# A change to a kernel

A Trainium2 kernel in raw Bass for eight cores. Each change is traced through the code before it is run; then its result is given, and at the end why.

## The inputs

The reference program's inputs, by name, type and shape, before any split over the cores:

~~~text
x: float32 [4, 512, 512]
ctx_1024: float32 [4, 512, 256]
L0_xattn_in_proj_w: float32 [512, 256]
L0_xattn_conv_w: float32 [512, 4]
L0_xattn_conv_b: float32 [512]
L0_xattn_x_proj_w: float32 [48, 512]
L0_xattn_dt_proj_w: float32 [512, 16]
L0_xattn_dt_proj_b: float32 [512]
L0_xattn_A_log: float32 [512, 16]
L0_xattn_D: float32 [512]
L0_ffn_lut: float32 [16]
L0_ffn_gate_idx: int32 [1376, 512]
L0_ffn_up_idx: int32 [1376, 512]
L0_ffn_down_idx: int32 [512, 1376]
~~~

## The kernel

This version passes the check below. Parts that the changes do not touch are left out, as marked.

~~~python
from contextlib import ExitStack
import concourse.bass as bass
import concourse.mybir as mybir
ALU = mybir.AluOpType
ACT = mybir.ActivationFunctionType
AX = mybir.AxisListType
F32 = mybir.dt.float32
F16 = mybir.dt.float16
I32 = mybir.dt.int32
I16 = mybir.dt.int16
P = 128
EPS = 1e-5
INTER = 1376
CORES = 8
def mamba_ffn(nc, ctx_t, x_gate, x_own, win_t, conv_w, conv_b, xproj_t, dt_t, dt_b, a_log, d_skip, lut_rep, shape_c,
              idx_gu, idx_dn, out):
    DM, L = ctx_t.shape
    DI = win_t.shape[1]
    DS = a_log.shape[1]
    DR = dt_t.shape[0]
    KC = conv_w.shape[1]
    NX = xproj_t.shape[1]
    TO, HID = x_own.shape
    ET, KM, TT, ST = DI // P, DM // P, TO // P, HID // P
    OWN = L - TO
    NLUT = 16
    NPAIR = NLUT // 2
    HALF = P // 2
    KG = HID // HALF
    JT = -(-INTER // P)
    NH = 2 * JT
    JD = 5
    NS = NH + JD
    TREE = JT - JD
    GRP = 2
    NGRP = DS // GRP
    DEC_RING = 3
    FAR, EVEN = 2, 6
    HSLOTS = 4
    YSLOTS = 3
    RING = 4
    ACT_LINES = (5, 3, 1, 6, 2, 4, 0)
    LINES = len(ACT_LINES)
    PLANES = NLUT // 2
    def rows(j):
        return min(P, INTER - j * P)
    def width(s):
        return KG * rows(s // 2) if s < NH else 2 * HID
    def gu_col(s):
        return sum(width(t) for t in range(s))
    def units(s):
        return [(c, min(512, width(s) - c)) for c in range(0, width(s), 512)]
    def unit_no(s):
        return sum(len(units(t)) for t in range(s))
    b_d = nc.dram_tensor("b_scratch", [DS, L], F32, kind="Internal").ap()
    ctx = ExitStack()
    with ctx:
        def sem(name):
            return ctx.enter_context(nc.semaphore(name))
        def sb(name, shape, dt=F32, stack=ctx):
            return stack.enter_context(nc.sbuf_tensor(name, shape, dt))
        bank = [ctx.enter_context(nc.psum_tensor(f"bank{i}", [P, 512], F32)) for i in range(8)]
        w_gu = sb("w_gu", [P, 2 * KG * INTER], F16)
        idx_d = sb("idx_d", [P, TREE, HID], I16)
        delta = sb("delta", [P, ET, L])
        du = sb("du", [P, ET, L])
        x1 = sb("x1", [P, TT, HID])
        gz = sb("gz", [P, TT, DI])
        acc_d = sb("acc_d", [P, TT, DI])
        z_t = sb("z_t", [P, TT, DI])
        ct = sb("ct", [P, TT, DS])
        neg_a = sb("neg_a", [P, ET, DS])
        cw = sb("cw", [P, ET, KC])
        vec = sb("vec", [P, 3, ET])
        halves = sb("halves", [P, 2 * ET])
# ... lines 76 to 87 left out
        sc = sb("sc", [P, 8])
        out_scale, tanh_scale = sc[:, 0:1], sc[:, 1:2]
        half = sb("half", [P, ST])
        stats = sb("stats", [P, ST, 6])
# ... lines 92 to 95 left out
        nsc = sb("nsc", [P, 3, TT])
        zn = x1[:].rearrange("p a (b t) -> p (a b) t", t=TO)
        z_tanh = z_t[:].rearrange("p a (b t) -> p (a b) t", t=TO)
        with ExitStack() as before:
            xpad = sb("xpad", [P, ET, L + KC - 1], stack=before)
            conv_diag = sb("conv_diag", [P, 2, KC, P], stack=before)
            warm = sb("warm", [P, 512], F16, stack=before)
            d_diag = sb("d_diag", [P, ET, P], stack=before)
            u_sb = sb("u_sb", [P, ET, L], stack=before)
            v_half = sb("v_half", [P, ET, L], stack=before)
            v_tanh = sb("v_tanh", [P, ET, L], stack=before)
            xg_sb = sb("xg_sb", [P, ST, HID], stack=before)
            xproj_sb = sb("xproj_sb", [P, ET, NX], stack=before)
            dt_sb = sb("dt_sb", [DR, DI], stack=before)
            xdbl = sb("xdbl", [NX, L], stack=before)
            sb("pad", [P, 564], stack=before)
            ctx_sb = sb("ctx_sb", [P, KM, L], stack=before)
            win_sb = sb("win_sb", [P, KM, DI], stack=before)
        with ExitStack() as scanning:
            sb("under_wd", [P, JD * HID], stack=scanning)
            y_part = sb("y_part", [P, YSLOTS, TT, DI], stack=scanning)
            assert TREE * HID == YSLOTS * TT * DI
            h = sb("h", [P, HSLOTS, ET, L], stack=scanning)
            b_rows = sb("b_rows", [P, 2, GRP, L], stack=scanning)
        wd = sb("wd", [P, JT, 2, HID], F16)
        wd_hi, wd_lo = wd[:, :, 0, :], wd[:, :, 1, :]
        pair = sb("pair", [P, 2, NPAIR, HID])
        bit0 = sb("bit0", [P, 2, HID], I16)
        bits = sb("bits", [P, 3, HID], I16)
        sb("rest", [P, HSLOTS * ET * L + 2 * GRP * L - 2 * NPAIR * HID - 5 * HID // 2])
        with ExitStack() as decoding:
            plane = sb("plane", [P, PLANES, 2 * KG * P], F16, stack=decoding)
            idx_in = sb("idx_in", [P, 2, KG * P], I32, stack=decoding)
            idx_s = sb("idx_s", [P, 2, 2 * KG * P], I16, stack=decoding)
        xn = sb("xn", [P, TT, KG, 2, HALF])
        xt_hi = sb("xt_hi", [P, KG, TO], F16)
        xt_lo = sb("xt_lo", [P, KG, TO], F16)
        g_tanh = sb("g_tanh", [P, RING, TO])
        q_gate = sb("q_gate", [P, RING, TO])
        h_hi = sb("h_hi", [P, JT, TO], F16)
        sb("under_planes", [P, PLANES * KG * P - TT * HID * 2 - KG * TO - 2 * RING * TO - JT * TO // 2])
        out_sb = sb("out_sb", [P, TT, HID])
        h_lo = sb("h_lo", [P, JT, TO], F16)
        names = """warm_ready cw_loaded cb_loaded vec_loaded consts_loaded lut_loaded xg_loaded proj_loaded
            x_loaded
            idxd_loaded half_ready halves_ready proj_half pad_zero setup_act diag_ready skip_diag lut_step table_ready xp_ready xpad_ready v_ready
            vh_ready u_ready xdbl_ready xdbl_copied dt_ready abs_ready relu_ready exp_ready w_ready t_ready ln_ready
            lnt_ready delta_ready du_ready ctt_ready ct_ready ud_ready ud_copied zstat zpow zn_ready ztanh_ready
            gz_ready gzt_ready gz_copied b_stored idx_cast planes_ready plane_free unit_ready unit_copied db_done dec_done scan_done
            ht_ready yp_ready y_even y_odd merged accd_done x1_ready fin_stat npow xn_ready xnt_ready xhi_ready
            xlo_ready
            bit0_ready masks_ready pairs_act line_seven picked level wdhi_ready wdlo_ready gu_ready tanh_ready q_ready
            hs_ready hhi_ready hlo_ready dn_ready out_ready out_stored""".split()
        S = {name: sem(name) for name in names}
        idx_loaded = [sem(f"idx_loaded{i}") for i in range(2)]
        in_loaded = [sem(f"in_loaded{k}") for k in range(KM)]
        conv_step = [sem(f"conv_step{i}") for i in range(2)]
        b_loaded = [sem(f"b_loaded{i}") for i in range(2)]
        block = ctx.enter_context(nc.Block())
        DEC_BANK = (0, 1, 2)
        CONV_BANK = (7, 3, 4, 5)
        CONV_PE = 2
        XP_ORDER = (2, 0, 3, 1)
        U_ORDER = (2, 3, 0, 1)
        V_COUNT = {2: 1, 3: 2, 0: 4, 1: 6}
        WARM = 9
        WARM_TURN = 8
        GU_BANK = (7, 0, 1, 2)
        OUT_BANK = (3, 4)
        TURN_BANK = (3, 4)
        DECAY_BANK = (5, 6, 7)
        IN_SCAN = 2
        TILES = (2,) * 10 + (1,) * 5 + (0,)
        SCAN_STEPS = [IN_SCAN + sum(TILES[:n]) for n in range(DS + 1)]
        assert SCAN_STEPS[DS] == NS and all(TILES[:DS - 1])
        def group(s):
            return sum(s >= SCAN_STEPS[n] for n in range(DS))
        def offset(s):
            g = group(s)
            return sum(width(t) for t in range(SCAN_STEPS[g - 1] if g else 0, s))
        def planes_through(g):
            return PLANES * (IN_SCAN + g)
        GATES = ((0,), (1, 2), (3, 4), (5,), (6, 7), (8, 9), (10,))
        assert len(GATES) == TREE + 1 and [j for g in GATES for j in g] == list(range(JT))
        def idx_count(s):
            return sum(16 if t < NH else 32 for t in range(s % 2, s + 1, 2))
        def decay_bank(n, et):
            return bank[DECAY_BANK[(n * ET + et) % DEC_RING]]
        @block.sync
        def _(sp):
            def load_idx(s):
                if s >= 2:
                    sp.wait_ge(S["idx_cast"], s - 1)
                if s < NH:
                    w = width(s)
                    sp.dma_start(idx_in[:, s % 2, 0:w], idx_gu[:, gu_col(s):gu_col(s) + w])\
                        .then_inc(idx_loaded[s % 2], 16)
                else:
                    j = s - NH
                    for side in range(2):
                        sp.dma_start(idx_in[side * HALF:(side + 1) * HALF, s % 2, :].rearrange("p (a h) -> p a h", a=2),
                                     idx_dn[:, j * HID:(j + 1) * HID].rearrange("(a p) h -> p a h", a=2))\
                            .then_inc(idx_loaded[s % 2], 16)
            for k in range(KM):
                sp.dma_start(ctx_sb[:, k, :], ctx_t[k * P:(k + 1) * P, :]).then_inc(in_loaded[k], 16)
                sp.dma_start(win_sb[:, k, :], win_t[k * P:(k + 1) * P, :]).then_inc(in_loaded[k], 16)
            sp.dma_start(xproj_sb[:], xproj_t.rearrange("(t p) k -> p t k", p=P)).then_inc(S["proj_loaded"], 16)
            sp.dma_start(dt_sb[:], dt_t).then_inc(S["proj_loaded"], 16)
            sp.wait_ge(in_loaded[KM - 1], 32)
            load_idx(0)
            sp.dma_start(xg_sb[:], x_gate.rearrange("(s p) h -> p s h", p=P)).then_inc(S["xg_loaded"], 16)
            load_idx(1)
            load_idx(2)
            sp.wait_ge(S["xdbl_copied"], 2)
            sp.dma_start(b_d, xdbl[DR:DR + DS, :]).then_inc(S["b_stored"], 16)
            sp.wait_ge(S["b_stored"], 16)
            sp.wait_ge(S["xp_ready"], ET)
            for g in range(NGRP):
                if g >= 2:
                    for s in range(SCAN_STEPS[(g - 2) * GRP], SCAN_STEPS[(g - 1) * GRP]):
                        if s + 2 < NS:
                            load_idx(s + 2)
                    sp.wait_ge(S["db_done"], (g - 1) * GRP)
                sp.dma_start(b_rows[:, g % 2], b_d[g * GRP:(g + 1) * GRP, :].partition_broadcast(P))\
                    .then_inc(b_loaded[g % 2], 16)
                if g == 1:
                    load_idx(3)
            for s in range(SCAN_STEPS[DS - 2 * GRP], NS - 2):
                load_idx(s + 2)
            sp.wait_ge(S["idx_cast"], NS)
            sp.dma_start(out_sb[:], x_own.rearrange("(c p) h -> p c h", p=P)).then_inc(S["x_loaded"], 16)
            sp.wait_ge(S["out_ready"], 2)
            sp.dma_start(out[0:P, :], out_sb[:, 0, :]).then_inc(S["out_stored"], 16)
            for c in range(2):
                cols = slice(c * (HID // 2), (c + 1) * (HID // 2))
                sp.wait_ge(S["out_ready"], 3 + c)
                sp.dma_start(out[P:TO, cols], out_sb[:, 1, cols]).then_inc(S["out_stored"], 16)
            sp.wait_ge(S["out_stored"], 3 * 16)
        @block.gpsimd
        def _(pool):
            pool.memset(half[:], -0.5).then_inc(S["half_ready"], 1)
            for et in range(ET):
                pool.memset(xpad[:, et, 0:KC - 1], 0.0).then_inc(S["pad_zero"], 1)
            pool.wait_ge(S["cb_loaded"], 16)
            pool.tensor_scalar(cb_half, vec[:, 0, :], 0.5, 1.0, ALU.mult, ALU.mult).then_inc(S["halves_ready"], 1)
            pool.wait_ge(S["proj_loaded"], 32)
            pool.tensor_scalar(xproj_sb[:], xproj_sb[:], 0.5, 1.0, ALU.mult, ALU.mult).then_inc(S["proj_half"], 1)
            pool.wait_ge(S["vec_loaded"], 48)
            pool.tensor_scalar(d_half, vec[:, 2, :], 0.5, 1.0, ALU.mult, ALU.mult).then_inc(S["halves_ready"], 1)
            pool.wait_ge(S["consts_loaded"], 16)
            pool.wait_ge(S["halves_ready"], 2)
            for et in range(ET):
                pool.tensor_scalar(d_diag[:, et, :], ident, d_half[:, et:et + 1], 1.0, ALU.mult, ALU.mult)\
                    .then_inc(S["skip_diag"], 1)
            pool.wait_ge(S["zstat"], ST + 3)
            pool.wait_ge(S["half_ready"], 1)
            pool.tensor_tensor(zsc[:, 2, :], zsc[:, 0, :], half[:], ALU.pow).then_inc(S["zpow"], 1)
            pool.wait_ge(S["zpow"], 1)
            pool.tensor_scalar(zsc[:, 3, :], zsc[:, 2, :], 0.5, 1.0, ALU.mult, ALU.mult).then_inc(S["zpow"], 1)
            pool.wait_ge(S["zpow"], 2)
            for st in range(ST):
                pool.tensor_scalar(zn[:, st, :], xg_sb[:, st, 0:TO], zsc[:, 1, st:st + 1], zsc[:, 3, st:st + 1],
                                   ALU.add, ALU.mult).then_inc(S["zn_ready"], 1)
            pool.dma_start(idx_d[:], idx_dn[:, JD * HID:].rearrange("p (j h) -> p j h", j=TREE)).then_inc(S["idxd_loaded"], 16)
            def state(n):
                g = n // GRP
                if n == 1:
                    pool.wait_ge(S["db_done"], 1)
                else:
                    pool.wait_ge(S["planes_ready"], planes_through(n - 1))
                if n % GRP == 0:
                    pool.wait_ge(b_loaded[g % 2], 16 * (g // 2 + 1))
                if n >= HSLOTS:
                    pool.wait_ge(S["ht_ready"], (n - HSLOTS + 1) * TT)
                pool.tensor_tensor(h[:, n % HSLOTS], du[:],
                                   b_rows[:, g % 2, n % GRP:n % GRP + 1, :].to_broadcast([P, ET, L]),
                                   ALU.mult).then_inc(S["db_done"], 1)
            def add(n):
                pool.wait_ge(S["yp_ready"], (n + 1) * TT)
                if n == 0:
                    pool.wait_ge(S["ud_copied"], TT)
                if n % 2 == 0:
                    if n >= 2:
                        pool.wait_ge(S["y_even"], 16 * (n // 2))
                    pool.dma_start(acc_d[:], y_part[:, n % YSLOTS], accum_op=ALU.add).then_inc(S["y_even"], 16)
                else:
                    if n >= 5:
                        pool.wait_ge(S["y_odd"], 16 * ((n - 3) // 2))
                    pool.dma_start(z_t[:], y_part[:, n % YSLOTS], accum_op=ALU.add).then_inc(S["y_odd"], 16)
            def merge():
                pool.wait_ge(S["yp_ready"], (DS - 1) * TT)
                pool.wait_ge(S["planes_ready"], planes_through(DS - 1))
                pool.wait_ge(S["y_odd"], 16 * (DS // 2 - 2))
                pool.tensor_tensor(z_t[:], z_t[:], y_part[:, (DS - 2) % YSLOTS], ALU.add).then_inc(S["merged"], 1)
                pool.wait_ge(S["merged"], 1)
                pool.wait_ge(S["y_even"], 16 * (DS // 2 - 1))
                pool.tensor_tensor(acc_d[:], acc_d[:], z_t[:], ALU.add).then_inc(S["merged"], 1)
            pool.wait_ge(S["zn_ready"], ST)
            for n in range(1, DS):
                if n == DS - 1:
                    add(n - 2)
                state(n)
                if 2 <= n < DS - 1 and n != 3:
                    add(n - 2)
            merge()
# ... lines 301 to 304 left out
            def low_down(j):
                pool.wait_ge(S["wdhi_ready"], j + 1)
                pool.tensor_tensor(wd_lo[:, JD + j, :], pair[:, j % 2, 0, :], wd_hi[:, JD + j, :], ALU.subtract)\
                    .then_inc(S["wdlo_ready"], 1)
# ... lines 309 to 311 left out
        def _(act):
# ... lines 313 to 316 left out
            with nc.allow_non_contiguous_dma(reason="512 numbers each"):
                act.dma_start(vec[:, 0, :], conv_b.rearrange("(t p) -> p t", p=P)).then_inc(S["cb_loaded"], 16)
                act.wait_ge(in_loaded[KM - 1], 32)
                act.dma_start(vec[:, 1, :], dt_b.rearrange("(t p) -> p t", p=P)).then_inc(S["vec_loaded"], 16)
                act.dma_start(vec[:, 2, :], d_skip.rearrange("(t p) -> p t", p=P)).then_inc(S["vec_loaded"], 16)
            act.dma_start(neg_a[:], a_log.rearrange("(t p) n -> p t n", p=P)).then_inc(S["vec_loaded"], 16)
            def copy_unit(s, i):
                c, w = units(s)[i]
                k = unit_no(s) + i
                act.wait_ge(S["unit_ready"], k + 1)
                if s < NH:
                    act.copy(w_gu[:, gu_col(s) + c:gu_col(s) + c + w], bank[DEC_BANK[k % 3]][:, 0:w])\
                        .then_inc(S["unit_copied"], 1)
                else:
                    r = slice(i * HALF, (i + 1) * HALF)
                    act.copy(wd_hi[r, s - NH, :], bank[DEC_BANK[k % 3]][0:HALF, :])
                    act.copy(wd_lo[r, s - NH, :], bank[DEC_BANK[k % 3]][HALF:P, :]).then_inc(S["unit_copied"], 1)
            def copy_units(s):
                for i in range(len(units(s))):
                    copy_unit(s, i)
            def cast(s):
                act.wait_ge(idx_loaded[s % 2], idx_count(s))
                w, g, c = width(s), group(s), offset(s)
                if g >= 2:
                    act.wait_ge(S["planes_ready"], planes_through(g - 2))
                act.activation(idx_s[:, g % 2, c:c + w], idx_in[:, s % 2, 0:w], ACT.Identity, bias=below)\
                    .then_inc(S["idx_cast"], 1)
            def decay(r):
                n, et = r // ET, r % ET
                if r >= DEC_RING:
                    act.wait_ge(S["scan_done"], r - DEC_RING + 1)
                if n == 0:
                    act.wait_ge(S["delta_ready"], et + 1)
                act.activation(decay_bank(n, et)[:], delta[:, et, :], ACT.Exp,
                               scale=neg_a[:, et, n:n + 1]).then_inc(S["dec_done"], 1)
            def weigh(n):
# ... lines 353 to 355 left out
                if n == 1:
                    act.wait_ge(S["gz_ready"], 1)
                    part = z_t
                else:
                    part = y_part[:, n % YSLOTS]
                if m >= 0 and m % 2 == 0:
                    act.wait_ge(S["y_even"], 16 * (m // 2 + 1))
                if m >= 3 and m % 2 == 1:
                    act.wait_ge(S["y_odd"], 16 * ((m - 1) // 2))
                for tt in range(TT):
                    act.wait_ge(S["ht_ready"], n * TT + tt + 1)
                    act.mul(part[:, tt, :], bank[TURN_BANK[tt]][:], ct[:, tt, n:n + 1]).then_inc(S["yp_ready"], 1)
            for i, et in enumerate(XP_ORDER):
                act.wait_ge(S["xp_ready"], i + 1)
                act.copy(xpad[:, et, KC - 1:], bank[3 + et][:]).then_inc(S["xpad_ready"], 1)
            act.wait_ge(S["consts_loaded"], 16)
            act.wait_ge(S["halves_ready"], 1)
            for i, et in enumerate(U_ORDER):
                if et < CONV_PE:
                    act.wait_ge(S["v_ready"], et + 1)
                    act.activation(delta[:, et, :], bank[CONV_BANK[et]][:], ACT.Identity, bias=vec[:, 0, et:et + 1])\
                        .then_inc(S["vh_ready"], 1)
                    act.activation(v_tanh[:, et, :], bank[CONV_BANK[et]][:], ACT.Tanh, scale=0.5,
                                   bias=cb_half[:, et:et + 1]).then_inc(S["vh_ready"], 1)
                else:
                    act.wait_ge(conv_step[et - CONV_PE], KC)
                    act.activation(v_tanh[:, et, :], delta[:, et, :], ACT.Tanh, scale=0.5).then_inc(S["vh_ready"], 1)
                if i == 0:
# ... lines 384 to 390 left out
            for et in range(ET):
                act.wait_ge(S["dt_ready"], et + 1)
                act.wait_ge(S["u_ready"], U_ORDER.index(et) + 1)
                act.activation(v_half[:, et, :], bank[CONV_BANK[et]][:], ACT.Abs, bias=vec[:, 1, et:et + 1])\
                    .then_inc(S["abs_ready"], 1)
                act.activation(delta[:, et, :], bank[CONV_BANK[et]][:], ACT.Relu, bias=vec[:, 1, et:et + 1])\
                    .then_inc(S["relu_ready"], 1)
                act.wait_ge(S["abs_ready"], et + 1)
# ... lines 399 to 416 left out
            for n in range(DS):
                for r in range(n * ET + DEC_RING, (n + 1) * ET):
                    decay(r)
                if n and TILES[n] == 1:
                    cast(SCAN_STEPS[n])
                if n:
                    own = range(SCAN_STEPS[n - 1], SCAN_STEPS[n])
                    for s in own:
                        for k in range(len(units(s))):
                            if (s, k) != (own[0], 0):
                                copy_unit(s, k)
                            if (s, k) == (own[0], 1) and TILES[n] == 2:
                                cast(SCAN_STEPS[n] + 1)
                if n == 0:
# ... lines 431 to 446 left out
            def line(j, k):
                if j >= 2 and k == 6:
                    act.wait_ge(S["picked"], 2 * (j - 1))
                if j >= 2 and k == 4:
                    act.wait_ge(S["level"], j - 1)
                if j >= 2 and k == 0:
                    act.wait_ge(S["wdlo_ready"], j - 1)
                act.activation(pair[:, j % 2, k, :], bit0[:, j % 2, :], ACT.Identity, scale=lut_d[:, k:k + 1],
                               bias=lut_all[:, 2 * k:2 * k + 1]).then_inc(S["pairs_act"], 1)
            def high_down(j):
                act.wait_ge(S["level"], j + 1)
                if j == 0:
                    act.wait_ge(S["scan_done"], DS * ET)
                    act.wait_ge(S["merged"], 2)
                act.copy(wd_hi[:, JD + j, :], pair[:, j % 2, 0, :]).then_inc(S["wdhi_ready"], 1)
            def gate(j):
                r = rows(j)
                act.wait_ge(S["gu_ready"], j + 1)
                if j >= RING:
                    act.wait_ge(S["q_ready"], j - RING + 1)
                act.activation(g_tanh[0:r, j % RING, :], bank[GU_BANK[j % 4]][0:r, 0:TO], ACT.Tanh,
                               scale=tanh_scale[0:r, :]).then_inc(S["tanh_ready"], 1)
            def high_h(j):
                r = rows(j)
                act.wait_ge(S["hs_ready"], j + 1)
                act.copy(h_hi[0:r, j, :], q_gate[0:r, j % RING, :]).then_inc(S["hhi_ready"], 1)
# ... lines 473 to 503 left out
        def _(dve):
            dve.memset(warm[:], 0.0).then_inc(S["warm_ready"], 1)
            dve.wait_ge(S["consts_loaded"], 16)
            dve.wait_ge(S["cw_loaded"], 16)
            dve.tensor_tensor(conv_diag[:].rearrange("p e k c -> p (e k) c"),
                              ident.unsqueeze(1).broadcast_to([P, CONV_PE * KC, P]),
                              cw[:, 0:CONV_PE, :].rearrange("p e k -> p (e k)").unsqueeze(2)
                              .broadcast_to([P, CONV_PE * KC, P]), ALU.mult).then_inc(S["diag_ready"], 1)
            step = S["lut_step"]
            dve.wait_ge(S["lut_loaded"], 16)
            dve.tensor_reduce(sc[:, 2:3], lut_in[:, NLUT // 2:], AX.X, ALU.max, apply_absolute_value=True)\
                .then_inc(step, 1)
            dve.wait_ge(step, 1)
# ... lines 517 to 529 left out
            dve.wait_ge(step, 7)
            dve.tensor_scalar(out_scale, sc[:, 4:5], lut_i[:, 0:1].bitcast(F32), 2.0 ** -5, ALU.mult, ALU.mult)\
                .then_inc(step, 1)
            twos = lut_all.rearrange("p (j two) -> p j two", two=2)
# ... lines 534 to 544 left out
            def planes(g, first, last, qs=range(PLANES)):
                w = sum(width(s) for s in range(first, last))
                c = offset(first)
                dve.wait_ge(S["idx_cast"], last)
                for q in qs:
                    if g and q + 1 < PLANES:
                        dve.wait_ge(S["plane_free"], (PLANES - 1) * (g - 1) + q + 1)
                    elif g:
                        dve.wait_ge(S["unit_ready"], unit_no(SCAN_STEPS[g - 1]))
                    dve.tensor_scalar(plane[:, q, c:c + w], idx_s[:, g % 2, c:c + w], float(q), None,
                                      ALU.is_equal).then_inc(S["planes_ready"], 1)
            def take(i):
                et = U_ORDER[i]
                dve.wait_ge(S["vh_ready"], V_COUNT[et])
                dve.scalar_tensor_tensor(u_sb[:, et, :], v_tanh[:, et, :], 1.0, delta[:, et, :],
                                         ALU.add, ALU.mult).then_inc(S["u_ready"], 1)
            dve.wait_ge(S["pad_zero"], ET)
            dve.wait_ge(S["cb_loaded"], 16)
            for et in range(CONV_PE, ET):
                dve.wait_ge(S["xpad_ready"], XP_ORDER.index(et) + 1)
                dve.tensor_scalar(delta[:, et, :], xpad[:, et, 0:L], cw[:, et, 0:1], vec[:, 0, et:et + 1],
                                  ALU.mult, ALU.add).then_inc(conv_step[et - CONV_PE], 1)
                for k in range(1, KC):
                    dve.wait_ge(conv_step[et - CONV_PE], k)
                    dve.scalar_tensor_tensor(delta[:, et, :], xpad[:, et, k:k + L], cw[:, et, k:k + 1],
                                             delta[:, et, :], ALU.mult, ALU.add).then_inc(conv_step[et - CONV_PE], 1)
            take(0)
            take(1)
# ... lines 573 to 587 left out
            def rounding(et):
                dve.wait_ge(S["w_ready"], et + 1)
                dve.scalar_tensor_tensor(v_tanh[:, et, :], v_tanh[:, et, :], 1.0, v_half[:, et, :],
                                         ALU.subtract, ALU.subtract).then_inc(S["t_ready"], 1)
            def finish_delta(et):
                dve.wait_ge(S["t_ready"], et + 1)
                dve.wait_ge(S["relu_ready"], et + 1)
                dve.tensor_tensor(delta[:, et, :], delta[:, et, :], v_tanh[:, et, :], ALU.subtract)\
                    .then_inc(S["lnt_ready"], 1)
                dve.wait_ge(S["ln_ready"], et + 1)
                dve.wait_ge(S["lnt_ready"], et + 1)
                dve.tensor_tensor(delta[:, et, :], delta[:, et, :], du[:, et, :], ALU.add)\
                    .then_inc(S["delta_ready"], 1)
            def delta_u(et):
                dve.wait_ge(S["delta_ready"], et + 1)
                dve.scalar_tensor_tensor(du[:, et, :], delta[:, et, :], 0.5, u_sb[:, et, :],
                                         ALU.mult, ALU.mult).then_inc(S["du_ready"], 1)
# ... lines 605 to 617 left out
            def scans(n):
                dve.wait_ge(S["db_done"], n + 1)
                for et in range(ET):
                    dve.wait_ge(S["dec_done"], n * ET + et + 1)
                    dve.tensor_tensor_scan(h[:, n % HSLOTS, et, :], decay_bank(n, et)[:],
                                           h[:, n % HSLOTS, et, :], 0.0, ALU.mult, ALU.add).then_inc(S["scan_done"], 1)
# ... lines 624 to 630 left out
            def lowest_bit(j):
                if j == 0:
                    dve.wait_ge(S["idxd_loaded"], 16)
                    dve.wait_ge(S["db_done"], DS)
                if j >= 2:
                    dve.wait_ge(S["pairs_act"], (j - 1) * LINES)
                    dve.wait_ge(S["line_seven"], j - 1)
                dve.tensor_scalar(bit0[:, j % 2, :], idx_d[:, j, :], 1, None, ALU.bitwise_and)\
                    .then_inc(S["bit0_ready"], 1)
            def line_seven(j):
                dve.wait_ge(S["bit0_ready"], j + 1)
                if j < 2:
                    dve.wait_ge(S["ht_ready"], (DS - 2 + 2 * j) * TT)
                else:
                    dve.wait_ge(S["picked"], 2 * (j - 2) + 1)
                dve.tensor_scalar(pair[:, j % 2, NPAIR - 1, :], bit0[:, j % 2, :], lut_d[:, NPAIR - 1:NPAIR],
                                  lut_all[:, NLUT - 2:NLUT - 1], ALU.mult, ALU.add).then_inc(S["line_seven"], 1)
            def mask(j, i):
                if j >= 1:
                    if i < 2:
                        dve.wait_ge(S["picked"], 2 * (j - 1) + i + 1)
                    else:
                        dve.wait_ge(S["level"], j)
                dve.tensor_scalar(bits[:, i, :], idx_d[:, j, :], 2 << i, None, ALU.bitwise_and)\
                    .then_inc(S["masks_ready"], 1)
            def select(j, i):
                k = NPAIR >> (i + 1)
                dst = pair[:, j % 2].rearrange("p (k two r) w -> p k two r w", two=2, r=1 << i)
                if i == 0:
                    dve.wait_ge(S["pairs_act"], (j + 1) * LINES)
                    dve.wait_ge(S["line_seven"], j + 1)
                else:
                    dve.wait_ge(S["picked"], 2 * j + i)
                dve.wait_ge(S["masks_ready"], 3 * j + i + 1)
                dve.copy_predicated(dst[:, :, 0, 0, :], bits[:, i:i + 1, :].to_broadcast([P, k, HID]),
                                    dst[:, :, 1, 0, :]).then_inc(S["level"] if i == 2 else S["picked"], 1)
                if i == 0 and j:
                    for k in GATES[j - 1]:
                        low_h(k)
                if i == 0 and j + 2 < TREE:
                    if j:
                        lowest_bit(j + 2)
                    line_seven(j + 2)
                if i and j + 1 < TREE:
                    mask(j + 1, i - 1)
                if i == 2 and j + 1 < TREE:
                    mask(j + 1, 2)
            def gate(j):
                r = rows(j)
                dve.wait_ge(S["tanh_ready"], j + 1)
                if j >= RING:
                    dve.wait_ge(S["hlo_ready"], j - RING + 1)
                dve.scalar_tensor_tensor(q_gate[0:r, j % RING, :], g_tanh[0:r, j % RING, :], 1.0,
                                         bank[GU_BANK[j % 4]][0:r, 0:TO], ALU.add, ALU.mult).then_inc(S["q_ready"], 1)
                dve.wait_ge(S["q_ready"], j + 1)
                dve.scalar_tensor_tensor(q_gate[0:r, j % RING, :], bank[GU_BANK[j % 4]][0:r, TO:2 * TO], 2.0 ** -42,
                                         q_gate[0:r, j % RING, :], ALU.mult, ALU.mult).then_inc(S["hs_ready"], 1)
            def low_h(j):
                r = rows(j)
                dve.wait_ge(S["hhi_ready"], j + 1)
                dve.tensor_tensor(h_lo[0:r, j, :], q_gate[0:r, j % RING, :], h_hi[0:r, j, :], ALU.subtract)\
                    .then_inc(S["hlo_ready"], 1)
# ... lines 693 to 697 left out
            for tt in range(TT):
                step = 6 * tt
                dve.wait_ge(S["ht_ready"], (DS - 1) * TT + tt + 1)
                dve.scalar_tensor_tensor(acc_d[:, tt, :], bank[TURN_BANK[tt]][:], ct[:, tt, DS - 1:DS],
                                         acc_d[:, tt, :], ALU.mult, ALU.add).then_inc(S["accd_done"], 1)
                dve.wait_ge(S["accd_done"], tt + 1)
                dve.tensor_tensor(x1[:, tt], acc_d[:, tt], gz[:, tt], ALU.mult).then_inc(S["fin_stat"], 1)
                dve.wait_ge(S["fin_stat"], step + 1)
                dve.tensor_tensor(x1[:, tt], x1[:, tt], out_sb[:, tt], ALU.add).then_inc(S["fin_stat"], 1)
                dve.wait_ge(S["fin_stat"], step + 2)
                dve.bn_stats(stats2[:, tt, :], x1[:, tt, :]).then_inc(S["fin_stat"], 1)
                dve.wait_ge(S["fin_stat"], step + 3)
                dve.bn_aggr(mv2[:, tt, :], stats2[:, tt, :]).then_inc(S["fin_stat"], 1)
                dve.wait_ge(S["fin_stat"], step + 4)
                dve.tensor_scalar(nsc[:, 0, tt:tt + 1], mv2[:, tt, 1:2], EPS, 2.0 ** -16, ALU.add, ALU.mult)\
                    .then_inc(S["fin_stat"], 1)
                dve.tensor_scalar(nsc[:, 1, tt:tt + 1], mv2[:, tt, 0:1], -1.0, None, ALU.mult)\
                    .then_inc(S["fin_stat"], 1)
                if tt == 0:
                    lowest_bit(1)
            dve.wait_ge(S["unit_ready"], unit_no(NS))
            for tt in range(TT):
                dve.wait_ge(S["npow"], tt + 1)
                dve.tensor_scalar(xn[:, tt], x1[:, tt].rearrange("p (g w) -> p g w", w=HALF).unsqueeze(2)
                                  .broadcast_to([P, KG, 2, HALF]), nsc[:, 1, tt:tt + 1], nsc[:, 2, tt:tt + 1],
                                  ALU.add, ALU.mult).then_inc(S["xn_ready"], 1)
                if tt == 0:
                    for i in range(3):
                        mask(0, i)
                    line_seven(0)
            line_seven(1)
            lowest_bit(2)
            for g in range(KG // 2):
                dve.wait_ge(S["xhi_ready"], g + 1)
                dve.tensor_tensor(xt_lo[:, 2 * g:2 * g + 2, :], bank[3 + g][:].rearrange("p (a t) -> p a t", t=TO),
                                  xt_hi[:, 2 * g:2 * g + 2, :], ALU.subtract).then_inc(S["xlo_ready"], 1)
            for j in range(TREE):
                for i in range(3):
                    select(j, i)
                for i in GATES[j]:
                    gate(i)
            for i in GATES[TREE - 1]:
                low_h(i)
            for i in GATES[TREE]:
                gate(i)
                low_h(i)
            for c in range(2 * TT):
                tt, cols = c // 2, slice((c % 2) * (HID // 2), (c % 2 + 1) * (HID // 2))
                dve.wait_ge(S["dn_ready"], tt + 1)
                dve.scalar_tensor_tensor(out_sb[:, tt, cols], bank[OUT_BANK[tt]][:, cols], out_scale, x1[:, tt, cols],
                                         ALU.mult, ALU.add).then_inc(S["out_ready"], 1)
        @block.tensor
        def _(pe):
            def decode(s):
                g, c0 = group(s), offset(s)
                for i, (c, w) in enumerate(units(s)):
                    k = unit_no(s) + i
                    last = s + 1 == SCAN_STEPS[g] and i + 1 == len(units(s))
                    if k >= 3:
                        pe.wait_ge(S["unit_copied"], k - 2)
                    for q in range(PLANES):
                        if i == 0 and g and s == SCAN_STEPS[g - 1]:
                            pe.wait_ge(S["planes_ready"], planes_through(g - 1) + q + 1)
                        if i == 0 and g == 0:
                            pe.wait_ge(S["planes_ready"], s * PLANES + q + 1)
                        if s == 0 and i == 0:
                            pe.wait_ge(S["table_ready"], 1)
                        m = pe.matmul(bank[DEC_BANK[k % 3]][:, 0:w], table[:, q, :], plane[:, q, c0 + c:c0 + c + w],
                                      start=(q == 0), stop=(q == PLANES - 1))
                        if last and q + 1 < PLANES:
                            m.then_inc(S["plane_free"], 1)
                    m.then_inc(S["unit_ready"], 1)
            pe.wait_ge(S["warm_ready"], 1)
            for _ in range(WARM):
                pe.matmul(bank[0][:], warm[:, 0:P], warm[:], start=True, stop=True)
            for k in range(KM):
                pe.wait_ge(in_loaded[k], 32)
                for et in XP_ORDER:
                    m = pe.matmul(bank[3 + et][:], win_sb[:, k, et * P:(et + 1) * P], ctx_sb[:, k, :],
                                  start=(k == 0), stop=(k == KM - 1))
                    if k == KM - 1:
                        m.then_inc(S["xp_ready"], 1)
            pe.wait_ge(S["pad_zero"], ET)
            for et in range(CONV_PE):
                pe.wait_ge(S["diag_ready"], 1)
                pe.wait_ge(S["xpad_ready"], XP_ORDER.index(et) + 1)
                for k in range(KC):
                    m = pe.matmul(bank[CONV_BANK[et]][:], conv_diag[:, et, k, :], xpad[:, et, k:k + L],
                                  start=(k == 0), stop=(k == KC - 1))
                m.then_inc(S["v_ready"], 1)
            pe.wait_ge(S["proj_loaded"], 32)
            pe.wait_ge(S["proj_half"], 1)
            pe.wait_ge(S["xpad_ready"], ET)
            for i, et in enumerate(U_ORDER):
                pe.wait_ge(S["u_ready"], i + 1)
                m = pe.matmul(bank[6][0:NX, :], xproj_sb[:, et, :], u_sb[:, et, :],
                              start=(i == 0), stop=(i == ET - 1))
            m.then_inc(S["xdbl_ready"], 1)
            pe.wait_ge(S["xdbl_copied"], 2)
            for et in range(ET):
                if et < CONV_PE:
                    pe.wait_ge(S["vh_ready"], V_COUNT[et])
                pe.matmul(bank[CONV_BANK[et]][:], dt_sb[:, et * P:(et + 1) * P], xdbl[0:DR, :],
                          start=True, stop=True).then_inc(S["dt_ready"], 1)
            for tt in range(TT):
                m = pe.transpose(bank[6][:, tt * NX:(tt + 1) * NX], xdbl[:, OWN + tt * P:OWN + (tt + 1) * P],
                                 ident[0:NX, 0:NX])
            m.then_inc(S["ctt_ready"], 1)
            decode(0)
            pe.wait_ge(S["skip_diag"], ET)
            pe.wait_ge(S["u_ready"], ET)
            pe.wait_ge(S["relu_ready"], ET)
            for tt in range(TT):
                for et in range(ET):
                    m = pe.matmul(bank[TURN_BANK[tt]][:, et * P:(et + 1) * P], u_sb[:, et, OWN + tt * P:OWN + (tt + 1) * P],
                                  d_diag[:, et, :], start=True, stop=True)
                m.then_inc(S["ud_ready"], 1)
            decode(1)
            def turn_gate(tt):
                pe.wait_ge(S["gz_ready"], 1)
                pe.wait_ge(S["yp_ready"], tt + 1)
                for st in range(ST):
                    m = pe.transpose(bank[TURN_BANK[tt]][:, st * P:(st + 1) * P], zn[:, st, tt * P:(tt + 1) * P], ident)
                m.then_inc(S["gzt_ready"], 1)
            def turn(n):
                for tt in range(TT):
                    if n == 0:
                        pe.wait_ge(S["ud_copied"], tt + 1)
                    elif n == 1:
                        pe.wait_ge(S["gz_copied"], tt + 1)
                    else:
                        pe.wait_ge(S["yp_ready"], (n - 1) * TT + tt + 1)
                    for et in range(ET):
                        if tt == 0:
                            pe.wait_ge(S["scan_done"], n * ET + et + 1)
                        m = pe.transpose(bank[TURN_BANK[tt]][:, et * P:(et + 1) * P],
                                         h[:, n % HSLOTS, et, OWN + tt * P:OWN + (tt + 1) * P], ident)
                    m.then_inc(S["ht_ready"], 1)
            for n in range(DS):
                turn(n)
                for s in range(SCAN_STEPS[n], SCAN_STEPS[n + 1]):
                    decode(s)
                if n == 0:
                    for tt in range(TT):
                        turn_gate(tt)
            pe.wait_ge(S["accd_done"], TT)
            for _ in range(WARM_TURN):
                pe.matmul(bank[GU_BANK[0]][:], table[:, 0, :], table[:, 0:4, :].rearrange("p q c -> p (q c)"),
                          start=True, stop=True)
            for tt in range(TT):
                pe.wait_ge(S["xn_ready"], tt + 1)
                for g in range(KG // 2):
                    for a in range(2):
                        m = pe.matmul(bank[3 + g][:, (a * TT + tt) * P:(a * TT + tt + 1) * P],
                                      xn[:, tt, 2 * g + a].rearrange("p two w -> p (two w)"), ident, is_transpose=True,
                                      start=(tt == 0 and a == 0), stop=(tt == TT - 1 and a == 1))
                    if tt == TT - 1:
                        m.then_inc(S["xnt_ready"], 1)
            def gate_up(j):
                r = rows(j)
                if j == 0:
                    pe.wait_ge(S["unit_copied"], unit_no(NS))
                if j >= 4:
                    pe.wait_ge(S["hs_ready"], j - 3)
                both = ((xt_hi, S["xhi_ready"]), (xt_lo, S["xlo_ready"]))
                if j == 0:
                    order = [(part, g, i) for i in range(2) for part in range(2) for g in range(KG)]
                else:
                    order = [(part, g, i) for part in range(2) for g in range(KG) for i in range(2)]
                for k, (part, g, i) in enumerate(order):
                    v, ready = both[i]
                    c0 = gu_col(2 * j + part)
                    if j == 0 and part == 0:
                        pe.wait_ge(ready, g // 2 + 1)
                    m = pe.matmul(bank[GU_BANK[j % 4]][0:r, part * TO:(part + 1) * TO],
                                  w_gu[:, c0 + g * r:c0 + (g + 1) * r], v[:, g, :],
                                  start=(k == 0), stop=(k + 1 == len(order)), skip_group_check=True)
                m.then_inc(S["gu_ready"], 1)
            def down(j, tt):
                r = rows(j)
                toks = slice(tt * P, (tt + 1) * P)
                for i, (v, w) in enumerate(((h_hi, wd_hi), (h_lo, wd_hi), (h_hi, wd_lo))):
                    m = pe.matmul(bank[OUT_BANK[tt]][:], v[0:r, j, toks], w[0:r, j, :],
                                  start=(j == 0 and i == 0), stop=(j == JT - 1 and i == 2))
                if j == JT - 1:
                    m.then_inc(S["dn_ready"], 1)
            def down_waits(j):
                pe.wait_ge(S["hlo_ready"], j + 1)
                if j >= JD:
                    pe.wait_ge(S["wdlo_ready"], j - JD + 1)
                if j == 0:
                    pe.wait_ge(S["xlo_ready"], KG // 2)
            for j in range(JT):
                gate_up(j)
                if j >= 4:
                    down_waits(j - 4)
                    for tt in range(TT):
                        down(j - 4, tt)
            for tt in range(TT):
                for j in range(JT - 4, JT):
                    if tt == 0:
                        down_waits(j)
                    down(j, tt)
def build(nc, shapes):
    args = [nc.dram_tensor(f"in_{k}", shape, dt, kind="ExternalInput").ap() for k, shape, dt in shapes]
    out = nc.dram_tensor("out_0", [256, 512], F32, kind="ExternalOutput").ap()
    mamba_ffn(nc, *args, out)
def kernel(x, ctx_1024, L0_xattn_in_proj_w, L0_xattn_conv_w, L0_xattn_conv_b, L0_xattn_x_proj_w,
           L0_xattn_dt_proj_w, L0_xattn_dt_proj_b, L0_xattn_A_log, L0_xattn_D, L0_ffn_lut,
           L0_ffn_gate_idx, L0_ffn_up_idx, L0_ffn_down_idx):
    import numpy as np
    import concourse.bacc as bacc
    from concourse.bass_utils import run_bass_kernel_spmd
    part, half = 128, 64
    def lay(a):
        return np.ascontiguousarray(np.asarray(a))
    x, ctx = lay(x), lay(ctx_1024)
    nb, tokens, hid = x.shape
    own = tokens // 2
    gate, up, down = lay(L0_ffn_gate_idx), lay(L0_ffn_up_idx), lay(L0_ffn_down_idx)
    inter = gate.shape[0]
    blocks = []
    for j in range(0, inter, part):
        for w in (gate, up):
            tile = w[j:j + part]
            blocks.append(tile.reshape(-1, hid // half, half).transpose(2, 1, 0).reshape(half, -1))
    gu = np.concatenate(blocks, axis=1)
    idx_gu = lay(np.concatenate([gu, gu], axis=0))
    n_tiles = -(-inter // part)
    padded = np.zeros((n_tiles * part, hid), down.dtype)
    padded[:inter] = down.T
    idx_dn = lay(padded.reshape(n_tiles, part, hid).transpose(1, 0, 2).reshape(part, -1))
    lut = lay(L0_ffn_lut)
    nl = lut.shape[0] // 2
    lut_rep = lay(np.concatenate([np.concatenate([np.tile(lut[:nl], (half, 1)), np.tile(lut[nl:], (half, 1))], axis=0),
                                  np.tile(lut, (part, 1))], axis=1))
    p = np.arange(part)
    shape_c = np.zeros((part, 2 * part + 2), np.float32)
    shape_c[:, :part] = p[:, None] == p[None, :]
    shape_c[:, part:2 * part] = (p[:, None] % half) == (p[None, :] % half)
    shape_c[:, 2 * part] = -nl * (p // half)
    shared = {
        "win_t": lay(np.asarray(L0_xattn_in_proj_w).T), "conv_w": lay(L0_xattn_conv_w), "conv_b": lay(L0_xattn_conv_b),
        "xproj_t": lay(np.asarray(L0_xattn_x_proj_w).T), "dt_t": lay(np.asarray(L0_xattn_dt_proj_w).T),
        "dt_b": lay(L0_xattn_dt_proj_b), "a_log": lay(L0_xattn_A_log), "d_skip": lay(L0_xattn_D),
        "lut_rep": lut_rep, "idx_gu": idx_gu, "idx_dn": idx_dn,
    }
    names = ["ctx_t", "x_gate", "x_own", "win_t", "conv_w", "conv_b", "xproj_t", "dt_t", "dt_b", "a_log", "d_skip",
             "lut_rep", "shape_c", "idx_gu", "idx_dn"]
    in_maps = []
    for core in range(2 * nb):
        b, h = divmod(core, 2)
        window = np.zeros_like(ctx[b])
        window[(1 - h) * own:] = ctx[b, :(1 + h) * own]
        cols = np.concatenate([np.arange(h * own, (h + 1) * own), np.arange((1 - h) * own, (2 - h) * own)])
        core_c = shape_c.copy()
        core_c[:, -1] = h
        arrays = dict(shared, ctx_t=lay(window.T), x_gate=lay(x[b][:, cols]), x_own=lay(x[b, h * own:(h + 1) * own]),
                      shape_c=core_c)
        in_maps.append({f"in_{k}": arrays[k] for k in names})
# ... lines 958 to 961 left out
    for core in range(2 * nb):
# ... lines 963 to 966 left out
~~~

## The check

Each version is built for the chip and then run in the instruction-level simulator with its race detector on. The run must end, and the outputs must be finite and agree with the reference within bounds. A version can fail by a data race, a semaphore race, a deadlock, NaN or inf, wrong values, a read of memory that it has not written, or a refusal by the build. The simulator fills memory that was never written with NaN and refuses most reads of bytes that still belong to an earlier tile. The race detector takes semaphore waits and drains, with what follows from them, as order. Queue order serves between TensorE's matmuls and transposes, except in the row-tile case below; on another engine it does not order a compute instruction's write after an earlier compute instruction's read, whatever the distance. It also counts as data races, when nothing orders them, two engines on one PSUM bank and 32-partition quadrant, reads included; two matmuls from different row tiles of one tiling mode into one bank and quadrant; and two Pool instructions in which different Q7 cores both read or both write the same 16 partitions, the cores being counted from each operand's start partition. A wait on an engine's compute instruction covers its earlier compute instructions. Most reads of SBUF or PSUM bytes last written under another tensor's name are refused, padding included.

## Change 1, to the kernel above

~~~diff
--- before.py
+++ after.py
@@ -743,7 +743,7 @@
                 low_h(i)
             for c in range(2 * TT):
                 tt, cols = c // 2, slice((c % 2) * (HID // 2), (c % 2 + 1) * (HID // 2))
-                dve.wait_ge(S["dn_ready"], tt + 1)
+                dve.wait_ge(S["dn_ready"], 1 if tt == 0 else c)
                 dve.scalar_tensor_tensor(out_sb[:, tt, cols], bank[OUT_BANK[tt]][:, cols], out_scale, x1[:, tt, cols],
                                          ALU.mult, ALU.add).then_inc(S["out_ready"], 1)
         @block.tensor
@@ -770,21 +770,32 @@
             pe.wait_ge(S["warm_ready"], 1)
             for _ in range(WARM):
                 pe.matmul(bank[0][:], warm[:, 0:P], warm[:], start=True, stop=True)
-            for k in range(KM):
+            def project(k, et):
+                m = pe.matmul(bank[3 + et][:], win_sb[:, k, et * P:(et + 1) * P], ctx_sb[:, k, :],
+                              start=(k == 0), stop=(k == KM - 1))
+                if k == KM - 1:
+                    m.then_inc(S["xp_ready"], 1)
+            def convolve(et, ks):
+                if 0 in ks:
+                    pe.wait_ge(S["diag_ready"], 1)
+                    pe.wait_ge(S["xpad_ready"], XP_ORDER.index(et) + 1)
+                for k in ks:
+                    m = pe.matmul(bank[CONV_BANK[et]][:], conv_diag[:, et, k, :], xpad[:, et, k:k + L],
+                                  start=(k == 0), stop=(k == KC - 1))
+                if KC - 1 in ks:
+                    m.then_inc(S["v_ready"], 1)
+            for k in range(KM - 1):
                 pe.wait_ge(in_loaded[k], 32)
                 for et in XP_ORDER:
-                    m = pe.matmul(bank[3 + et][:], win_sb[:, k, et * P:(et + 1) * P], ctx_sb[:, k, :],
-                                  start=(k == 0), stop=(k == KM - 1))
-                    if k == KM - 1:
-                        m.then_inc(S["xp_ready"], 1)
+                    project(k, et)
+            pe.wait_ge(in_loaded[KM - 1], 32)
+            for et in XP_ORDER[:ET - 1]:
+                project(KM - 1, et)
             pe.wait_ge(S["pad_zero"], ET)
-            for et in range(CONV_PE):
-                pe.wait_ge(S["diag_ready"], 1)
-                pe.wait_ge(S["xpad_ready"], XP_ORDER.index(et) + 1)
-                for k in range(KC):
-                    m = pe.matmul(bank[CONV_BANK[et]][:], conv_diag[:, et, k, :], xpad[:, et, k:k + L],
-                                  start=(k == 0), stop=(k == KC - 1))
-                m.then_inc(S["v_ready"], 1)
+            convolve(0, range(0, 2))
+            project(KM - 1, XP_ORDER[ET - 1])
+            convolve(0, range(2, KC))
+            convolve(1, range(KC))
             pe.wait_ge(S["proj_loaded"], 32)
             pe.wait_ge(S["proj_half"], 1)
             pe.wait_ge(S["xpad_ready"], ET)
@@ -873,12 +884,12 @@
                                   w_gu[:, c0 + g * r:c0 + (g + 1) * r], v[:, g, :],
                                   start=(k == 0), stop=(k + 1 == len(order)), skip_group_check=True)
                 m.then_inc(S["gu_ready"], 1)
-            def down(j, tt):
+            def down(j, tt, cols=slice(0, HID)):
                 r = rows(j)
                 toks = slice(tt * P, (tt + 1) * P)
                 for i, (v, w) in enumerate(((h_hi, wd_hi), (h_lo, wd_hi), (h_hi, wd_lo))):
-                    m = pe.matmul(bank[OUT_BANK[tt]][:], v[0:r, j, toks], w[0:r, j, :],
-                                  start=(j == 0 and i == 0), stop=(j == JT - 1 and i == 2))
+                    m = pe.matmul(bank[OUT_BANK[tt]][:, cols], v[0:r, j, toks], w[0:r, j, cols],
+                                  start=(j == 0 and i == 0), stop=(j == JT - 1 and i == 2), skip_group_check=True)
                 if j == JT - 1:
                     m.then_inc(S["dn_ready"], 1)
             def down_waits(j):
@@ -893,11 +904,12 @@
                     down_waits(j - 4)
                     for tt in range(TT):
                         down(j - 4, tt)
-            for tt in range(TT):
+            for j in range(JT - 4, JT):
+                down_waits(j)
+                down(j, 0)
+            for c in range(2):
                 for j in range(JT - 4, JT):
-                    if tt == 0:
-                        down_waits(j)
-                    down(j, tt)
+                    down(j, 1, slice(c * (HID // 2), (c + 1) * (HID // 2)))
 def build(nc, shapes):
     args = [nc.dram_tensor(f"in_{k}", shape, dt, kind="ExternalInput").ap() for k, shape, dt in shapes]
     out = nc.dram_tensor("out_0", [256, 512], F32, kind="ExternalOutput").ap()
~~~

### Trace

1. The diff, hunk by hunk.
   - DVE output loop: the wait on `dn_ready` changes from `tt + 1` to `1 if tt == 0 else c`. It reads bank[OUT_BANK[tt]], x1 and out_scale, and writes out_sb.
   - PE start: the projection loop is split into `project(k, et)` (banks 3+et, `xp_ready`) and `convolve(et, ks)` (CONV_BANK[et], `v_ready`). The last projection of the last k is placed between taps 1 and 2 of conv 0.
   - `down` takes `cols` and passes skip_group_check. It writes bank[OUT_BANK[tt]][:, cols] and reads w[0:r, j, cols].
   - PE tail: tt = 0 runs tiles 7..10 at full width, then tt = 1 runs them twice, for columns 0:256 and 256:512.

2. Projection order. XP_ORDER = (2, 0, 3, 1) and ET = 4 (CONV_BANK, XP_ORDER and U_ORDER have four entries). For k = 0..KM-2, all four et run into banks 5, 3, 6, 4 with start at k = 0. For k = KM-1, et 2, 0, 3 run first and bring `xp_ready` to 3. Then comes conv 0 with taps 0 and 1, then `project(KM - 1, 1)` into bank 4, which brings `xp_ready` to 4. Each et still has exactly one start and one stop, and `xp_ready` totals ET, which the SP wait `sp.wait_ge(S["xp_ready"], ET)` needs.

3. Can `convolve(0, range(0, 2))` block for ever ahead of the fourth projection? It waits `diag_ready` 1, which DVE raises after the warm memset, `consts_loaded` and `cw_loaded`; none of the printed waits before it needs `xp_ready`. It also waits `xpad_ready` >= XP_ORDER.index(0) + 1 = 2. ACT gives that after `act.wait_ge(S["xp_ready"], i + 1)` for i = 0 and 1, so with `xp_ready` 1 and 2, both of them already issued. `pad_zero` comes from Pool memsets preceded by nothing but another memset. The ACT setup lines are partly left out, but its printed copy loop needs only 2 here. No cycle appears.

4. Accumulation around the inserted projection. Conv 0 goes to CONV_BANK[0] = bank 7, while the inserted matmul goes to bank 4. On trn2 `first_mm` clears bits only in the bank it writes, and the inserted matmul has start False when KM > 1. Bank 7's partial sum from taps 0 and 1 is therefore kept, and taps 2..KC-1 add to it. `v_ready` is attached to the KC-1 tap only, once per et, reaching 1 and then 2 as ACT's `v_ready` waits expect. Bank 7 has no other printed user this early.

5. Conv 1 writes CONV_BANK[1] = bank 3, where projection et = 0 lay. `convolve(1, range(KC))` waits `xpad_ready` >= XP_ORDER.index(1) + 1 = 4, and ACT read bank 3 in the copy that gave value 2. The bank is free. Xpad row 1 is written by the copy that gave 4. Does ACT touch bank 4 while PE still writes it? The copy of et = 1 waits `xp_ready` 4, attached to the last matmul into bank 4. That holds.

6. Do the first two conv taps read a complete xpad row? Columns 0..KC-2 of row 0 come from the Pool memsets, covered by `pe.wait_ge(S["pad_zero"], ET)`, which still precedes the first `convolve`. The rest comes from the ACT copy. Both parts lie before taps 0 and 1.

7. `down` operands. HID is 512, since `out` is [256, 512], so cols are 0:256 and 256:512. The moving operand w[0:r, j, cols] is fp16 [r, 256], the output [128, 256] fp32, within one bank. r is 128 for j = 0..9 and 1376 - 1280 = 96 for j = 10, the same for both operands. Shapes agree.

8. Bits in bank 4. For tt = 1, `start` is True only at j = 0, i = 0, issued from the main loop at j = 4 with the default cols, so it sets bits over all 512 columns. Tiles 1..6 add at full width; tiles 7..10 add in halves with start False. Each half receives 4 × 3 = 12 matmuls. Column sums are complete, each exactly once. The stop flag on the first half has no effect on the bits, so values are not disturbed.

9. Waits of the removed tail. Formerly `down_waits(j)` ran under tt == 0 before `down(j, 0)`. Now it runs for j = 7..10 in the first loop, before both tt = 1 passes. `hlo_ready` 8..11 and `wdlo_ready` 3..6 are thus met before every reader; TREE = 11 - 5 = 6 agrees. For `h_lo`, the DVE order before them is unchanged, so there is no new wait cycle.

10. `dn_ready` counts. `down(10, 0)` gives 1. The first column half of tt = 1 gives 2 at j = 10, and the second half gives 3. DVE trips: c = 0 waits 1 (bank 3, columns 0:256), c = 1 waits 1 (bank 3, columns 256:512), c = 2 waits 2 (bank 4, columns 0:256), c = 3 waits 3 (bank 4, columns 256:512). Every wait can be met, and only PE increments the semaphore, in order. `out_ready` still reaches 4, and SP's waits 2, 3, 4 match the pieces it stores.

11. Trips c = 0 and c = 1 read bank 3 while PE writes bank 4: different banks, and PE makes no later write to bank 3. Those two are separated.

12. Trip c = 2: which PE instructions may run during its read? After the increment to 2, attached to `down(10, 1, slice(0, 256))`, PE issues twelve more matmuls with output `bank[OUT_BANK[tt]][:, cols]` = bank 4, columns 256:512, partitions 0..127. They begin with `down(7, 1, slice(256, 512))`. No wait stands between the two column passes: the loop over c contains only `down`, and `down` has no wait. DVE's c = 2 instruction reads bank 4, columns 0:256, partitions 0..127, after `dn_ready` 2 only. DVE does not wait for 3 until trip c = 3, and PE never waits on `out_ready`.

13. Do the disjoint columns save it? The Trainium skill's PSUM page states that a collision is per bank × quadrant: a TensorE write and a VectorE read of the same bank and quadrant collide even at disjoint columns, and the rule is to guard by bank, not by address. A bank is 2 KiB, so both 1 KiB halves are in bank 4 and all four quadrants are shared. The check names the same pair as a data race.

14. Could the timing keep them apart? Trips 0 and 1 can run while PE does its twelve matmuls for columns 0:256, after which DVE is waiting for value 2. It starts reading as the second twelve start. At 256 columns per matmul they take around a microsecond in all, so the read falls inside them; in any case no semaphore orders the pair. Before the change, the reader of bank 4 waited 2, raised by the final matmul of that bank, so the conflict is new.

15. Weighing. The early interleave keeps separate banks and satisfied waits; tail sums and counts are right; no build rule seems broken by the printed lines. What remains is the unordered pair on bank 4: DVE's trip c = 2 against PE's second column pass, present on every schedule. The forecast is a data race reported as a PSUM bank conflict.

Verdict before the run: it fails with a data race (chance of passing: 4 in 100).

### Result

The version failed with a data race.

~~~text
PsumBankConflict: PSUM bank conflict (core 0): DVE READ(bank4) and the earlier PE WRITE(bank4) both use PSUM bank 4, partitions 0-31, and nothing orders them: the earlier instruction is PE instruction #1065 and engine DVE is only synchronized with PE instructions through #1053.
Prior Instruction I-3115 :  PE Matmult out=[dt.float32@bank4_set+256:[[512, 128], [1, 256]]] in=[dt.float16@wd_set+11008:[[11264, 96], [1, 256]], dt.float16@h_hi_set+2688:[[2816, 96], [1, 128]]] start_tensor_calc=False stop_tensor_calc=True tile_size=(128, 128) tile_position=(0, 0)  update:S[dn_ready]++1
Current Instruction I-1685 : DVE TensorScalarPtr wait:S[dn_ready]>=2 out=[dt.float32@out_sb_set+512:[[1024, 128], [1, 256]]] in=[dt.float32@bank4_set:[[512, 128], [1, 256]], dt.float32@sc_set:[[8, 128], [1, 1]], dt.float32@x1_set+512:[[1024, 128], [1, 256]]] op0=AluOpType.mult reverse0=False op1=AluOpType.add reverse1=False apply_transpose=False is_tensor_scalar_addr=False is_scalar_tensor_tensor=True is_tensor_tensor_scan=False negate_second_output=False  update:S[out_ready]++1
~~~

## Trying a fix

Steps 12 and 13 found it: PE #1065 writes bank4+256, twelve past #1053, which `dn_ready` 2 covers. A repair can give the second column half another bank from tile 0. Bank 5 is free after `xlo_ready` 4; waiting for 3 would lose the early output.

~~~diff
--- before.py
+++ after.py
@@ -162,5 +162,5 @@
         WARM_TURN = 8
         GU_BANK = (7, 0, 1, 2)
-        OUT_BANK = (3, 4)
+        OUT_BANK = (3, 4, 5)
         TURN_BANK = (3, 4)
         DECAY_BANK = (5, 6, 7)
@@ -745,5 +745,5 @@
                 tt, cols = c // 2, slice((c % 2) * (HID // 2), (c % 2 + 1) * (HID // 2))
                 dve.wait_ge(S["dn_ready"], 1 if tt == 0 else c)
-                dve.scalar_tensor_tensor(out_sb[:, tt, cols], bank[OUT_BANK[tt]][:, cols], out_scale, x1[:, tt, cols],
+                dve.scalar_tensor_tensor(out_sb[:, tt, cols], bank[OUT_BANK[max(0, c - 1)]][:, cols], out_scale, x1[:, tt, cols],
                                          ALU.mult, ALU.add).then_inc(S["out_ready"], 1)
         @block.tensor
@@ -889,5 +889,5 @@
                 toks = slice(tt * P, (tt + 1) * P)
                 for i, (v, w) in enumerate(((h_hi, wd_hi), (h_lo, wd_hi), (h_hi, wd_lo))):
-                    m = pe.matmul(bank[OUT_BANK[tt]][:, cols], v[0:r, j, toks], w[0:r, j, cols],
+                    m = pe.matmul(bank[OUT_BANK[tt + (cols.start > 0)]][:, cols], v[0:r, j, toks], w[0:r, j, cols],
                                   start=(j == 0 and i == 0), stop=(j == JT - 1 and i == 2), skip_group_check=True)
                 if j == JT - 1:
@@ -903,6 +903,7 @@
                 if j >= 4:
                     down_waits(j - 4)
-                    for tt in range(TT):
-                        down(j - 4, tt)
+                    down(j - 4, 0)
+                    for c in range(2):
+                        down(j - 4, 1, slice(c * (HID // 2), (c + 1) * (HID // 2)))
             for j in range(JT - 4, JT):
                 down_waits(j)
~~~

Trip 2 reads bank 4 after its last matmul, while PE writes only bank 5; trip 3 reads bank 5 after `dn_ready` 3. Each half gets one start at tile 0 and 33 matmuls, and the counts stay 1, 2, 3. Bank 5 held turned `xn`, whose DVE reader is covered by `xlo_ready` 4. The main risk is a left-out late user of bank 5 or `OUT_BANK`, which is unlikely. Chance of passing: 92 in 100.

The patched version passed the check.

The pass confirms that moving the second column half to bank 5 from tile 0 cures the fault in the simulator's check; the patched version was not run on a chip. No wait is added, and the early output of the first half stays. The given-up part is the single full-width `down(j - 4, 1)`: tiles 0..6 now take 21 more matmuls. The change's `skip_group_check=True` stays.

## Why change 1 failed

The deciding rule, in the check's text and in the Trainium skill's PSUM page, is that two engines' accesses which nothing orders conflict per bank and 32-partition quadrant, even at disjoint columns. In the original kernel the wait for `tt + 1` covered bank 4's final matmul, so no PE write to that bank could still be running during a DVE read.

A chip would meet the fault too if the accesses overlap: the skill describes an error status and wrong read data. Not run.

The trace in hindsight. Steps 12 and 13 decided the case, and both hold: the first counted the matmuls left after the increment to 2, and the second set the bank × quadrant rule against the disjoint columns. A recount gives the trace's numbers for `wdlo_ready` 3..6, `hlo_ready` 8..11, `dn_ready` 1, 2, 3, and twelve tail matmuls per half. Step 14's claim that the read falls inside the second pass is a timing estimate, not shown by the message; the missing order suffices. Step 3 rests partly on left-out ACT setup lines. The patched version keeps the early projection and convolution interleave of steps 2 to 6 unchanged, so its pass settles those doubts for the check.

To carry over. When a matmul output is split by columns so that evacuation can begin earlier, check whether the remaining columns' matmuls still write the same PSUM bank and quadrants with nothing that orders them against the read. Disjoint columns alone do not separate PE from the DVE read; an order between them or another bank does.
